# A change to a kernel

A Trainium2 kernel in raw Bass. Each change is traced through the code before it is run; then its result is given, and at the end why.

## The inputs

From the reference program:

~~~python
kernel_name = 'mk_decoder_postln_d2_seqx_r4_792e1f'
~~~

The reference program's inputs, by name, type and shape:

~~~text
x: float32 [8, 256, 256]
ctx_768: float32 [8, 256, 192]
L0_attn_W_qkv: float32 [256, 768]
L0_attn_b_qkv: float32 [768]
L0_attn_W_vconv: float32 [256, 3]
L0_xattn_Wv: float32 [128, 256]
L0_xattn_bv: float32 [128]
L0_xattn_Wt: float32 [128, 192]
L0_xattn_bt: float32 [128]
L0_ffn_w1_w: float32 [1024, 256]
L0_ffn_w1_s: float32 [1024]
L0_ffn_w2_w: float32 [1024, 256]
L0_ffn_w2_s: float32 [1024]
L0_ffn_h1_w: float32 [1024, 1024]
L0_ffn_h1_s: float32 [1024]
L0_ffn_h2_w: float32 [1024, 1024]
L0_ffn_h2_s: float32 [1024]
L0_ffn_w3_w: float32 [256, 1024]
L0_ffn_w3_s: float32 [256]
L1_attn_Wqkv: float32 [768, 256]
L1_attn_bqkv: float32 [768]
L1_attn_Wout: float32 [256, 256]
L1_attn_bout: float32 [256]
L1_attn_proj: float32 [16, 16, 64]
L1_xattn_Wq: float32 [256, 256]
L1_xattn_bq: float32 [256]
L1_xattn_Wk: float32 [192, 256]
L1_xattn_bk: float32 [256]
L1_xattn_Wv: float32 [192, 256]
L1_xattn_bv: float32 [256]
L1_xattn_Wo: float32 [256, 256]
L1_xattn_bo: float32 [256]
L1_ffn_gate_w: float32 [256, 8]
L1_ffn_w1: float32 [8, 256, 1024]
L1_ffn_b1: float32 [8, 1024]
L1_ffn_w2: float32 [8, 1024, 256]
L1_ffn_b2: float32 [8, 256]
~~~

## The kernel

This version passes the check below. Parts that the changes do not touch are left out, as marked.

~~~python
from contextlib import ExitStack
import numpy as np
import concourse.bass as bass
from concourse import mybir
F32 = mybir.dt.float32
F32R = mybir.dt.float32r
U32 = mybir.dt.uint32
ALU = mybir.AluOpType
ACT = mybir.ActivationFunctionType
AX = mybir.AxisListType
P = 128
B, S, D = 8, 256, 256
DC = 192
TT = S // P
NT = B * TT
KC = D // P
CK = DC // 2
HID = 1024
FC = HID // P
NH, DH, M = 16, 16, 64
NE = 8
SB = 512
NSB = B * S // SB
BPS = SB // S
# ... lines 25 to 28 left out
CW = 1024
TOPK = 2
BT = 256
XPB = B * S // BT
NBK = (TOPK * B * S - NE) // BT + NE
NONE = 1 << 20
# ... lines 35 to 40 stand in the diff
AHEAD = 2
W1C, W2C = KC * HID + FC, FC * D + D
def f(ap):
    return ap.bitcast(F32)
class Line:
    def __init__(self, e, own):
        self.e, self.own, self.n, self.met = e, own, 0, {}
    def wait_ge(self, sem, value):
        if value > self.met.get(id(sem), 0):
            self.e.wait_ge(sem, value)
            self.met[id(sem)] = value
    def mark(self, made):
        made.then_inc(self.own, 1)
        self.n += 1
    def wait_own(self):
        self.wait_ge(self.own, self.n)
class Use:
    def __init__(self, bank, filled, full, drained, turn):
        self.ap, self.filled, self.full, self.drained, self.turn = bank, filled, full, drained, turn
        self.done = turn + 1
def in_rounds(items):
    order = []
    for n, (first, prio, name, args, at) in enumerate(items):
        for step, r in enumerate(range(at) if isinstance(at, int) else at):
            order.append((first + r, prio if isinstance(prio, int) else prio[step], first, n, name, step, args))
    return [x[4:] for x in sorted(order)]
def ab_steps():
    items = [(0, 0, "X", (0,), 1), (5, 0, "RC", (), 1), (0, 0, "WQ", (), 1)]
    items += [(max(0, b - 2), 0, "X", (b,), 1) for b in range(1, B)]
    items += [(4, 0, "P0", (), 1)]
# ... lines 71 to 76 stand in the diff
    for b in range(B):
        d = 4 + PAIRS * b
        e = d + 18
        items.append((d - 4, 5, "XT", (b,), 1))
        items.append((d - 2, 5, "DPRE", (b,), (0, 0, 2)))
        items += [(d - 1 + 2 * i, (3, 2, 4, 3), "QUAD", (b, i), (0, 1, 1, 3)) for i in range(QUADS)]
        items += [(d + 5 + 4 * c, 5, "DDR", (b, c), 1) for c in range(KC)]
        items.append((d + 10, 5, "DFIN", (b,), 4))
        items.append((e - 6, 5, "EPRE", (b,), (0, 1, 2, 7)))
        items += [(e + p, (0, 1, 2), "PAIR", (b, p), (0, 2, 4)) for p in range(PAIRS)]
        items += [(e + 8 + 4 * c, 5, "EDR", (b, c), 1) for c in range(KC)]
        items.append((e + 13, 5, "EFIN", (b,), (0, 1, 2, 4, 4, 5, 7, 8)))
    return in_rounds(items)
# ... lines 90 to 94 left out
def bank_order():
    every, low, held, upper, wide = range(8), range(6), range(6, 8), range(4, 8), range(8, 10)
    out = []
    takes = {("A", 0): "vqk", ("A", 1): "scu", ("A", 2): "p", ("A", 3): "o", ("A", 5): "x",
# ... lines 99 to 107 stand in the diff
        if name == "XT":
            out.append((("C", "x", *args), upper))
        elif name == "DPRE":
            out.append((("D", "qkv"[step], *args), upper))
        elif name == "QUAD" and step == 0:
            out.append((("D", "f", *args), wide))
        elif name == "QUAD" and step < 3:
            out.append((("D", "s", *args, step - 1), wide))
        elif name == "QUAD":
            out.append((("D", "a", *args), upper))
        elif name in ("DDR", "EDR"):
# ... lines 119 to 127 left out
        elif name in ("DFIN", "EFIN"):
# ... lines 129 to 139 left out
def build(nc, a, out):
    ctx, mid, early, late = ExitStack(), ExitStack(), ExitStack(), ExitStack()
    first_pieces, dw_scope, part, fpart, cpart = (ExitStack() for _ in range(5))
    with ctx:
        def sem(name):
            return ctx.enter_context(nc.semaphore(name))
        def sb(name, shape, dt=F32, scope=ctx, side="left"):
            return scope.enter_context(nc.sbuf_tensor(name, shape, dt, side=side))
        def hilo(name, shape, scope, side="left"):
            return [sb(f"{name}_{n}", shape, F32R, scope, side) for n in ("hi", "lo")]
        def ring(n, make):
            return [make(i) for i in range(n)]
        psum = ctx.enter_context(nc.psum_tensor("bank", [P, 8 * 512], F32))
        banks = [psum[:, i * 512:(i + 1) * 512] for i in range(8)] + [psum[:, i * 1024:(i + 1) * 1024] for i in range(2)]
        filled, drained = [sem(f"filled{i}") for i in range(10)], [sem(f"drained{i}") for i in range(10)]
        fills, turns, nth, use, turns_before = [0] * 10, [0] * 10, {}, {}, {}
# ... lines 156 to 172 left out
        before = sb("before", [P, P], F32R)
# ... lines 174 to 183 left out
        xt_hi = sb("xt_hi", [P, KC, B * S], F32R, mid)
        xt_lo = sb("xt_lo", [P, KC, B * S], F32R, mid)
        resid = ring(3, lambda i: sb(f"resid{i}", [P, TT, D], F32, mid))
        ctx_raw = ring(2, lambda i: sb(f"ctx_raw{i}", [CK, 2, S], F32, mid))
        ctx_t = ring(2, lambda i: hilo(f"ctx{i}", [CK, 2, S], mid))
# ... lines 189 to 193 left out
        slot_codes = nc.dram_tensor("slot_codes", (NE * B * S + BT, 1), U32, kind="Internal").ap()
        def xt(b):
            return [(xt_hi[:, k, b * S:(b + 1) * S], xt_lo[:, k, b * S:(b + 1) * S]) for k in range(KC)]
# ... lines 197 to 209 stand in the diff
        uT = ring(2, lambda i: sb(f"uT{i}", [P, KC, S], F32, early))
        cT = ring(2, lambda i: sb(f"cT{i}", [P, KC, S], F32, early))
        utok = ring(2, lambda i: sb(f"utok{i}", [P, TT, D], F32, early))
        ctok = ring(2, lambda i: sb(f"ctok{i}", [P, TT, D], F32, early))
        prob_a = ring(2, lambda i: sb(f"probA{i}", [P, 3 * P], F32, early))
# ... lines 215 to 227 stand in the diff
        l_ctx, l_piece = ring(2, lambda i: sem(f"l_ctx{i}")), ring(3, lambda i: sem(f"l_piece{i}"))
        l_rt, w_empty = sem("l_rt"), sem("w_empty")
        s_xdve, s_xpool, s_wqkv, s_bw, s_before = sem("xdve"), sem("xpool"), sem("wqkv"), sem("bw"), sem("before")
# ... lines 231 to 233 left out
        s_piece = sem("piece")
        scale_a = float(D) ** -0.5
        def third(w, k):
# ... lines 237 to 250 stand in the diff
        xe = [sbp(f"xe_{n}", [P, KC, S], F32R) for n in ("hi", "lo")]
        v_d = sbp("v_d", [P, TT, NH, 32])
        v_e = ring(2, lambda i: sbp(f"v_e{i}", [P, TT, NH, 32]))
# ... lines 254 to 256 left out
        cT2 = {k: [sbp(f"ctxT_{k}_{n}", [P, KC, S], F32R) for n in ("hi", "lo")] for k in "DE"}
        eq, ek = hilo("eq", [P, KC, D], part, "right"), hilo("ek", [CK, 2, D], part, "right")
        ev, eo = hilo("ev", [CK, 2, D], part, "right"), hilo("eo", [P, KC, D], part, "right")
# ... lines 260 to 292 left out
        sbf = lambda name, shape, dt=F32: sb(name, shape, dt, fpart, "right")
# ... lines 294 to 308 left out
        ycs = [sb(f"yc{b}", [P, TOPK, TT, D], F32, cpart, "right") for b in range(B)]
# ... lines 310 to 318 left out
        def product(pe, o, pairs, start=True, stop=True):
            n = len(pairs)
            for i, ((sh, sl), (mh, ml)) in enumerate(pairs):
                pe.e.matmul(o, sl, mh, start=start and i == 0, stop=False)
                pe.e.matmul(o, sh, ml, start=False, stop=False)
                made = pe.e.matmul(o, sh, mh, start=False, stop=stop and i == n - 1)
            return made
# ... lines 326 to 350 left out
        def ln_scale(dve, fam, b):
            _, mv, rstd = ln[fam][b % 2]
            dve.wait_ge(s_pow[fam], b + 1)
            dve.e.scalar_tensor_tensor(out=mv[:, :, 0], in0=mv[:, :, 0], scalar=-1.0, in1=rstd[:, :], op0=ALU.mult,
                                       op1=ALU.mult).then_inc(s_scale[fam], 1)
# ... lines 356 to 363 left out
        def ln_pe(pe, fam, b):
# ... lines 365 to 367 left out
            pe.wait_ge(u.drained, u.turn)
            transposes(pe, quarters(u.ap, x_tok[:, b * TT:(b + 1) * TT, :])).then_inc(u.filled, 1)
        def ln_hi(act, fam, b, hi):
            u = use[fam, "x", b]
            act.wait_ge(u.filled, u.full)
            act.e.activation(hi, u.ap[:, :].rearrange("p (c t) -> p c t", c=KC), ACT.Identity).then_inc(s_xhi[fam], 1)
        def ln_lo(dve, fam, b, hi, lo):
            u = use[fam, "x", b]
            dve.wait_ge(s_xhi[fam], b + 1)
            dve.e.tensor_tensor(lo, u.ap[:, :].rearrange("p (c t) -> p c t", c=KC), f(hi), ALU.subtract).then_inc(u.drained, 1)
# ... lines 378 to 381 left out
        def wait_xt(line, stage, b):
            u = use[stage, "x", b]
            line.wait_ge(u.drained, u.done)
# ... lines 385 to 421 left out
        def pool_program(pool):
            def split(pair, raw, done):
                pool.mark(pool.e.tensor_scalar(pair[0], raw, 1.0, 0.0, ALU.mult, ALU.add))
                pool.wait_own()
                pool.e.tensor_tensor(pair[1], raw, f(pair[0]), ALU.subtract).then_inc(done, 1)
            def piece(m):
                pool.wait_ge(l_piece[m % 3], 16 * (m // 3 + 1))
                if m >= 3:
                    old = piece_done(m - 3)
                    pool.wait_ge(old.filled, old.full)
                split([w[:, :] for w in wpiece[m % 3]], wraw[m % 3][:, :], s_piece)
# ... lines 433 to 442 left out
            for name, step, args in AB:
                if name == "X" and args[0] >= 2:
                    b, = args
                    pool.wait_ge(l_xt[b % 2], 16 * (b // 2 + 1))
                    split([x[:, :, b * S:(b + 1) * S] for x in (xt_hi, xt_lo)], xraw[b % 2][:, :, :], s_xpool)
                elif name == "RC":
                    pool.e.memset(f(ones_r[:, :]), 1.0).then_inc(s_rtmem, 1)
                    pool.e.memset(f(seen[:, :]), 0.0).then_inc(s_rtmem, 1)
# ... lines 451 to 456 stand in the diff
                        split([w[:, :, :] for w in pair], staged(1 - i, a[src]), s_bw)
                elif name == "A":
                    b, = args
                    if step == 0:
# ... lines 461 to 466 left out
                        for c in range(KC):
                            pool.e.tensor_scalar(uT[b % 2][:, c, :], vpad[b % 2][:, c, 2:S + 2], wconv[:, c, 2:3], 1.0,
                                                 ALU.mult, ALU.mult).then_inc(s_u, 1)
                    elif step == 3:
                        ln_pow(pool, "A", b)
                elif name == "B":
# ... lines 473 to 475 left out
                    elif step == 2:
                        u = use["B", "n", b]
                        pool.wait_ge(u.drained, u.done)
# ... lines 479 to 488 stand in the diff
                            ln_pow(pool, "C", b)
            for b in range(B - BPS, B):
                ln_pow(pool, "C", b)
            def add_bias(stage, b, bo, l_bo, n_bo):
                before_it = "C" if stage == "D" else "D"
# ... lines 494 to 508 left out
            for name, step, args in DE:
# ... lines 510 to 523 left out
                elif name == "EPRE" and step < 3:
# ... lines 525 to 528 left out
                    pool.e.tensor_tensor(qk_lo[:, :, :], qk_raw[:, :, :], f(qk_hi[:, :, :]), ALU.subtract).then_inc(s_qklo, 1)
# ... lines 530 to 573 left out
            def split_w(n):
                pool.wait_ge(s_w2hi, n + 1)
                pool.e.tensor_tensor(w2[n % 6][1][:, 1, :], w2_cols(*divmod(n, NQ))[:, 1, :], f(w2[n % 6][0][:, 1, :]),
                                     ALU.subtract).then_inc(s_w2lp, 1)
# ... lines 578 to 607 left out
        def sync_program(sp):
            def load(dst, src, done):
                sp.e.dma_start(dst, src).then_inc(done, 16)
            def piece(m):
                if m >= 3:
                    sp.wait_ge(s_piece, m - 2)
                load(wraw[m % 3][:, :], a["C_w"][m % NPIECE], l_piece[m % 3])
            for name, step, args in AB:
                if name == "X":
                    b, = args
                    if b >= 2:
                        sp.wait_ge(*((s_xdve, b - 1) if b < 4 else (s_xpool, b - 3)))
# ... lines 620 to 627 left out
                elif name == "WQ":
                    load(mask_a[:, :], a["mask_a"], l_mask)
                    load(b_bias[:, :], a["B_b"], l_ident)
                elif name == "WB":
                    load(staged(1, a["B_wv"]), a["B_wv"], l_stage[1])
# ... lines 633 to 638 stand in the diff
                    load(gw_raw[:, :, :], a["gate_w"], l_rt)
                    load(iota8[:, :], a["iota8"], l_rt)
                    load(codes[:, :, :], a["codes"], l_rt)
                    load(block_no[:, :], a["block_no"], l_rt)
                    load(row_no[:, :], a["row_no"], l_rt)
                    sp.wait_ge(s_bw, 1)
                    load(staging[1][:, 0:P], a["before"], l_stage[1])
                    sp.wait_ge(s_none, 1)
                    load(slot_codes.rearrange("(p n) one -> p (n one)", p=P), none_t[:, :], w_empty)
                elif name == "B" and step == 0:
# ... lines 649 to 657 stand in the diff
                    sp.wait_ge(s_bw, 2)
                    load(staged(0, a["D_w"]), a["D_w"], l_stage[0])
            sp.wait_ge(s_before, 1)
            load(staged(1, a["E_wq"]), a["E_wq"], l_stage[1])
            last = use["C", "y", B - 1]
            sp.wait_ge(last.drained, last.done)
# ... lines 664 to 668 left out
            sp.wait_ge(s_dw, 1)
# ... lines 670 to 674 left out
            sp.wait_ge(s_ew, 1)
            load(staged(1, a["E_wk"]), a["E_wk"], l_stage[1])
            sp.wait_ge(s_dwo, 1)
            load(staged(0, a["E_wv"]), a["E_wv"], l_stage[0])
            sp.wait_ge(s_ew, 2)
            load(staged(1, a["E_wo"]), a["E_wo"], l_stage[1])
            def stack_heads(b, which):
                n, held = 2 * b + which, split_qk[b % 2][which]
                sp.wait_ge(l_qk[b % 2], 16 * 2 * (b // 2))
                for part, (src, done) in enumerate(((qk_hi, s_qkhi), (qk_lo, s_qklo))):
                    sp.wait_ge(done, n + 1)
# ... lines 686 to 689 left out
                sp.wait_ge(w_qk[which], 16 * 8 * (b + 1))
                if b >= 2:
                    old = use["E", "s", b - 2, PAIRS - 1]
                    sp.wait_ge(old.filled, old.full)
                load(f((q_e if which else k_e)[b % 2]).rearrange("p j s -> p (j s)"),
                     held.rearrange("i r (d j) s -> (i r d) (j s)", j=4), l_qk[b % 2])
            for name, step, args in DE:
                b = args[0]
                if name == "EPRE" and step == 0:
                    sp.wait_ge(s_ctx, B + b - 1)
# ... lines 700 to 702 left out
                elif name == "EFIN" and step == 4:
                    sp.wait_ge(s_x["E"], b + 1)
                    load(x_rows[b * S:(b + 1) * S, :].rearrange("(t p) d -> p t d", p=P), x_tok[:, b * TT:(b + 1) * TT, :], w_rows[b % 2])
            for i in range(3):
                sp.wait_ge(w_y[i], 16 * BR * len(range(i, NBK, 3)))
# ... lines 708 to 710 left out
            for name, step, (b,) in GS:
                if step == 2:
                    sp.wait_ge(s_x["C"], B + b + 1)
                    load(out[b * TT:(b + 1) * TT].rearrange("t p d -> p t d"), x_tok[:, b * TT:(b + 1) * TT, :], w_out)
            sp.wait_ge(w_out, 16 * B)
            sp.wait_ge(w_empty, 16)
            for i in range(2):
# ... lines 718 to 723 stand in the diff
                    ub = {k: use["A", k, b] for k in "qkvscupo"}
                    if step == 0:
                        wait_x(pe, b)
                        for n, k in enumerate("vqk"):
                            u = ub[k]
                            hi, lo = (third(w, k) for w in wqkv)
                            pe.wait_ge(s_wqkv, n + 1)
                            pe.wait_ge(u.drained, u.turn)
                            for c in range(KC):
                                col = slice(c * P, (c + 1) * P)
                                made = product(pe, u.ap[:, c * S:(c + 1) * S],
                                               [((hi[:, i, col], lo[:, i, col]), x) for i, x in enumerate(xt(b))])
                            made.then_inc(u.filled, 1)
                    elif step == 1:
# ... lines 738 to 742 left out
                        pe.wait_ge(u.drained, u.turn)
# ... lines 744 to 752 left out
                        for u, src in ((ub["c"], cT[b % 2]), (ub["u"], uT[b % 2])):
                            pe.wait_ge(u.drained, u.turn)
                            transposes(pe, [(u.ap[:, t * D + c * P:t * D + (c + 1) * P], src[:, c, t * P:(t + 1) * P])
                                            for t in range(TT) for c in range(KC)]).then_inc(u.filled, 1)
                    elif step == 2:
                        u = ub["p"]
                        pe.wait_ge(ub["s"].drained, ub["s"].done)
                        pe.wait_ge(u.drained, u.turn)
                        transposes(pe, [(u.ap[:, j * P:(j + 1) * P], prob_a[b % 2][:, j * P:(j + 1) * P])
                                        for j in range(3)]).then_inc(u.filled, 1)
                    elif step == 3:
# ... lines 764 to 766 left out
                        pe.wait_ge(u.drained, u.turn)
# ... lines 768 to 775 left out
                elif name == "B":
                    b, = args
                    uv, ud = use["B", "v", b], use["B", "d", b]
                    if step == 1:
                        wait_xt(pe, "A", b)
                        pe.wait_ge(s_bw, 2)
                        pe.wait_ge(uv.drained, uv.turn)
# ... lines 783 to 787 left out
                    elif step == 2:
# ... lines 789 to 791 left out
                        pe.wait_ge(u.drained, u.turn)
# ... lines 793 to 798 left out
                    elif step == 4:
                        u = use["B", "r", b]
                        pe.wait_ge(s_dg, b + 1)
                        pe.wait_ge(u.drained, u.turn)
                        for t in range(TT):
                            made = pe.e.matmul(u.ap[:, t * P:(t + 1) * P], ones[:, :], dgt[b % 2][:, t, :], start=True, stop=True)
                        made.then_inc(u.filled, 1)
                        pe.wait_ge(ud.drained, ud.turn)
                        for t in range(TT):
                            made = pe.e.matmul(ud.ap[:, t * S:(t + 1) * S], vt[b % 4][:, 0, t * P:(t + 1) * P], vt[b % 4][:, 1, :],
                                               start=True, stop=True)
# ... lines 810 to 833 stand in the diff
                        m = s * NPIECE + 4 + layer * FC + o
                        wh, wl = wpiece[m % 3]
                        u = use["C", "h", s, layer, o]
                        pe.wait_ge(s_piece, m + 1)
                        pe.wait_ge(u.drained, u.turn)
                        for k in range(FC):
                            pe.wait_ge(s_hid, (s * 3 + layer) * FC + k + 1)
                            made = product(pe, u.ap[:, :], [((wh[:, k * P:(k + 1) * P], wl[:, k * P:(k + 1) * P]),
                                                             (xh[:, k, :], xl[:, k, :]))], k == 0, k == FC - 1)
                        made.then_inc(u.filled, 1)
                xh, xl = hid[0]
                m = s * NPIECE + NPIECE - 2
                for bi, b in enumerate(seqs):
                    u = use["C", "y", b]
                    pe.wait_ge(u.drained, u.turn)
                    for t in range(TT):
                        c0 = bi * S + t * P
                        for k in range(FC):
                            wh, wl = wpiece[(m + k // 4) % 3]
                            w0 = (k % 4) * D
                            pe.wait_ge(s_piece, m + k // 4 + 1)
                            pe.wait_ge(s_hid, (s * 3 + 2) * FC + k + 1)
# ... lines 856 to 859 left out
            def drain_heads(stage, b, c):
                u, last = use[stage, "t", b, c], use[stage, "a", b, 2 * c + 1]
                pe.wait_ge(last.drained, last.done)
                pe.wait_ge(u.drained, u.turn)
                into = u.ap[:, :].rearrange("p (t q h) -> p t q h", t=TT, q=2)
                transposes(pe, [(into[:, t, q], acc[stage][:, q, t * P:(t + 1) * P]) for t in range(TT) for q in range(2)]).then_inc(u.filled, 1)
            def finish(stage, step, b, wo, s_wo, n_wo):
                uc, uo = use[stage, "c", b], use[stage, "o", b]
                if step == 0:
                    last = use[stage, "t", b, KC - 1]
                    pe.wait_ge(last.drained, last.done)
                    pe.wait_ge(uc.drained, uc.turn)
                    transposes(pe, quarters(uc.ap, ctok2[stage])).then_inc(uc.filled, 1)
                elif step == 1:
                    hi, lo = cT2[stage]
                    pe.wait_ge(uc.drained, uc.done)
                    pe.wait_ge(s_wo, n_wo)
                    pe.wait_ge(uo.drained, uo.turn)
# ... lines 878 to 886 left out
            for name, step, args in DE:
                if name == "XT":
                    ln_pe(pe, "C", *args)
                elif name == "DPRE":
                    b, = args
                    u = use["D", "qkv"[step], b]
                    wait_xt(pe, "C", b)
                    pe.wait_ge(s_dw, 1)
                    pe.wait_ge(u.drained, u.turn)
# ... lines 896 to 908 left out
                elif name == "QUAD" and step == 0:
# ... lines 910 to 914 left out
                    pe.wait_ge(u.drained, u.turn)
# ... lines 916 to 921 left out
                elif name == "QUAD" and step < 3:
# ... lines 923 to 926 left out
                    pe.wait_ge(u.drained, u.turn)
# ... lines 928 to 933 left out
                elif name == "QUAD":
# ... lines 935 to 940 left out
                    pe.wait_ge(u.drained, u.turn)
# ... lines 942 to 951 left out
                elif name == "EPRE" and step:
# ... lines 953 to 961 left out
                    pe.wait_ge(u.drained, u.turn)
                    for j in range(2):
                        cols = slice(j * P, (j + 1) * P)
# ... lines 965 to 977 left out
                elif name == "PAIR" and step == 0:
# ... lines 979 to 981 left out
                    pe.wait_ge(u.drained, u.turn)
# ... lines 983 to 989 left out
                elif name == "PAIR" and step == 1:
# ... lines 991 to 993 left out
                    for i in range(2):
                        u = use["E", "p", b, p, i]
                        pe.wait_ge(u.drained, u.turn)
# ... lines 997 to 999 left out
                elif name == "PAIR" and args[1] % 2:
# ... lines 1001 to 1004 left out
                    pe.wait_ge(u.drained, u.turn)
# ... lines 1006 to 1014 left out
                elif name == "EFIN":
                    b, = args
                    finish("E", step, b, eo, s_ew, 4)
                    if step == 5:
# ... lines 1019 to 1021 left out
                        pe.wait_ge(u.drained, u.turn)
# ... lines 1023 to 1027 left out
                    elif step == 7:
# ... lines 1029 to 1033 left out
                        pe.wait_ge(u.drained, u.turn)
# ... lines 1035 to 1045 left out
            pe.wait_ge(u.drained, u.turn)
# ... lines 1047 to 1049 left out
            pe.wait_ge(u.drained, u.turn)
            transposes(pe, [(u.ap[:, t * NBK:(t + 1) * NBK], block_codes_f[:, t * P:(t + 1) * P]) for t in range(BR)]).then_inc(u.filled, 1)
            def block_x(j):
                u = use["F", "x", j]
                pe.wait_ge(l_xg[j % 4], 16 * BR * (j // 4 + 1))
                pe.wait_ge(u.drained, u.turn)
# ... lines 1056 to 1058 left out
            for name, step, (j, q) in FS:
                n = j * NQ + q
                if step == 0:
# ... lines 1062 to 1067 left out
                    pe.wait_ge(u.drained, u.turn)
# ... lines 1069 to 1073 left out
                elif step == 2:
                    (gh_h, gh_l), (h2, l2) = gh[n % 4], w2[n % 6]
                    u = use["F", "y", j]
                    if q == 0:
                        pe.wait_ge(u.drained, u.turn)
# ... lines 1079 to 1081 left out
                    for i in range(PAIR):
                        fc = q * PAIR + i
                        for t in range(BR):
                            st = slice(t * P, (t + 1) * P)
                            for k, (hh, ww) in enumerate(((gh_l, h2), (gh_h, l2), (gh_h, h2))):
                                made = pe.e.matmul(u.ap[:, t * D:(t + 1) * D], hh[:, i, st], ww[:, i, :],
                                                   start=fc == 0 and k == 0 and t == 0, stop=fc == FC - 1 and k == 2,
# ... lines 1089 to 1094 stand in the diff
                if name == "A":
                    b, = args
                    ub = {k: use["A", k, b] for k in "qkvscupo"}
                    if step == 0:
# ... lines 1099 to 1144 left out
                elif name == "B":
# ... lines 1146 to 1162 left out
                    elif step == 3:
# ... lines 1164 to 1168 left out
                        for t in range(TT):
                            made = act.e.activation(dgt[b % 2][:, t, :], ident[:, :], ACT.Identity, scale=rn[b % 4][:, TT + t:TT + t + 1])
                        made.then_inc(s_dg, 1)
                    elif step == 4:
# ... lines 1173 to 1175 left out
                        for t in range(TT):
                            made = act.e.activation(rec[b % 2][:, t, :], u.ap[:, 0:S], ACT.Identity, scale=rn[b % 4][:, t:t + 1])
                        made.then_inc(u.drained, 1)
                    elif step == 5:
# ... lines 1180 to 1198 stand in the diff
                        act.wait_ge(u.filled, u.full)
                        act.wait_ge(s_hid, (s * 3 + 1 + layer) * FC + o - 1)
                        act.e.activation(hf[o % 2][:, :], u.ap[:, :], ACT.Gelu, scale=scl[:, 2 + layer, o:o + 1]).then_inc(u.drained, 1)
            def keep_sums(stage, b, i):
                u = use[stage, "a", b, i]
                act.wait_ge(u.filled, u.full)
                if b or i >= 2:
                    old = use[stage, "t", *divmod(b * KC + i // 2 - 1, KC)]
# ... lines 1207 to 1219 left out
            for name, step, args in DE:
# ... lines 1221 to 1272 left out
                elif name == "PAIR" and step == 1:
# ... lines 1274 to 1279 left out
                    for i in range(2):
                        u = use["E", "p", b, p, i]
                        act.wait_ge(u.filled, u.full)
                        act.e.activation(prob_e[n % 3][:, i, :, :], u.ap[:, :].rearrange("p (k s) -> p k s", k=TT), ACT.Exp,
                                         scale=scale_e).then_inc(u.drained, 1)
# ... lines 1285 to 1339 left out
            for name, step, (b,) in GS:
                if step == 2:
                    ln_apply(act, "C", B + b, x_tok[:, b * TT:(b + 1) * TT, :])
        def vector_program(dve):
            def x_split(b):
                raw = xraw[b % 2]
                hi, lo = (x[:, :, b * S:(b + 1) * S] for x in (xt_hi, xt_lo))
                dve.wait_ge(l_xt[b % 2], 16 * (b // 2 + 1))
                dve.mark(dve.e.tensor_copy(hi, raw[:, :, :]))
                dve.wait_own()
                dve.e.tensor_tensor(lo, raw[:, :, :], f(hi), ALU.subtract).then_inc(s_xdve, 1)
            def w_split(pair, raw, done):
# ... lines 1352 to 1357 stand in the diff
                elif name == "WQ":
                    for n, k in enumerate("vqk"):
                        dve.wait_ge(l_wqkv[n], 16)
# ... lines 1361 to 1364 left out
                elif name == "A":
# ... lines 1366 to 1382 left out
                    elif step == 1:
# ... lines 1384 to 1388 left out
                        dve.e.tensor_scalar(nmx, mx, -scale_a, None, ALU.mult).then_inc(s_nm, 1)
                    elif step == 2:
# ... lines 1391 to 1396 left out
                        dve.e.scalar_tensor_tensor(out=ndiag_a[b % 2][:, :, :], in0=u.ap[:, :].rearrange("p (t k) -> p t k", t=TT)[:, :, 0:P],
                                                   scalar=-1.0, in1=ident[:, None, :].to_broadcast([P, TT, P]), op0=ALU.mult,
                                                   op1=ALU.mult).then_inc(u.drained, 1)
# ... lines 1400 to 1417 left out
                elif name == "B":
# ... lines 1419 to 1424 left out
                    elif step == 4:
# ... lines 1426 to 1428 left out
                        dve.e.scalar_tensor_tensor(out=recb[:, :, :], in0=recb[:, :, :], scalar=1e8,
                                                   in1=ud.ap[:, :].rearrange("p (t s) -> p t s", t=TT), op0=ALU.min,
                                                   op1=ALU.mult).then_inc(ud.drained, 1)
# ... lines 1432 to 1434 left out
                        dve.mark(dve.e.tensor_tensor(r[:, :, :], recb[:, :, :], x_tok[:, b * TT:(b + 1) * TT, :], ALU.add))
                        ln_stats(dve, "B", b, r)
                    elif step == 5:
# ... lines 1438 to 1472 stand in the diff
                if s == 0:
                    dve.wait_ge(l_stage[0], 32)
                    w_split([w[:, :, :] for w in dw], staged(0, a["D_w"]), s_dw)
                for b in seqs:
                    u, r = use["C", "y", b], resid[b % 3]
                    dve.wait_ge(u.filled, u.full)
                    dve.wait_ge(s_x["C"], b - 2)
                    for t in range(TT):
                        made = dve.e.tensor_tensor(r[:, t, :], u.ap[:, t * D:(t + 1) * D], s3b[:, :], ALU.mult)
# ... lines 1482 to 1517 left out
            def finish(stage, step, b):
                if step == 0:
                    u = use[stage, "c", b]
                    dve.wait_ge(s_cthi[stage], b + 1)
                    hi, lo = cT2[stage]
                    dve.e.tensor_tensor(lo[:, :, :], u.ap[:, :].rearrange("p (c s) -> p c s", c=KC), f(hi[:, :, :]),
                                        ALU.subtract).then_inc(u.drained, 1)
                elif step == 1:
# ... lines 1526 to 1528 left out
                    dve.wait_ge(s_x["C"], B)
# ... lines 1530 to 1536 left out
            for name, step, args in DE:
# ... lines 1538 to 1545 left out
                elif name == "QUAD" and step in (1, 2):
# ... lines 1547 to 1552 left out
                    dve.e.tensor_tensor(aw[n % 4][:, :, :], u.ap[:, :].rearrange("p (g s) -> p g s", g=2)[:, :, 0:3 * P],
                                        mask_d[:, None, :].to_broadcast([P, 2, 3 * P]), ALU.mult).then_inc(u.drained, 1)
# ... lines 1555 to 1565 left out
                elif name == "PAIR" and step == 0:
# ... lines 1567 to 1579 left out
                    dve.e.scalar_tensor_tensor(out=shift_e[n % 3][:, :, :], in0=scores, scalar=-lim,
                                               in1=top[:, :, None].to_broadcast([P, 2 * TT, S]), op0=ALU.max,
                                               op1=ALU.subtract).then_inc(u.drained, 1)
                elif name == "EFIN":
# ... lines 1584 to 1622 left out
                    elif step == 7:
# ... lines 1624 to 1635 left out
                        dve.e.scalar_tensor_tensor(out=slot[b % 2][:, :, :], in0=idf[:, :, 0:TOPK], scalar=float(B * S),
                                                   in1=rank[:, :, 0:TOPK], op0=ALU.mult, op1=ALU.add).then_inc(s_slot, 1)
# ... lines 1638 to 1671 left out
            dve.e.tensor_scalar(wrow_i[:, :], expert_of[:, :], float(P), row_no[:, 0:1], ALU.mult, ALU.add).then_inc(s_fw, 1)
# ... lines 1673 to 1684 left out
            def split_w(n):
                j, q = divmod(n, NQ)
                dve.wait_ge(s_w1hi, n + 1)
                dve.e.tensor_tensor(w1[n % 4][1][:, :, :], w1_cols(j, q), f(w1[n % 4][0][:, :, :]), ALU.subtract).then_inc(s_w1lo, 1)
                dve.wait_ge(s_w2hi, n + 1)
                dve.e.tensor_tensor(w2[n % 6][1][:, 0, :], w2_cols(j, q)[:, 0, :], f(w2[n % 6][0][:, 0, :]),
                                    ALU.subtract).then_inc(s_w2lo, 1)
            def block_x(j):
                u = use["F", "x", j]
                dve.wait_ge(s_xghi, j + 1)
                dve.e.tensor_tensor(xgt[j % 2][1][:, :, :], u.ap[:, :].rearrange("p (c t) -> p c t", c=KC), f(xgt[j % 2][0][:, :, :]),
                                    ALU.subtract).then_inc(u.drained, 1)
# ... lines 1697 to 1699 left out
            for name, step, (j, q) in FS:
                n = j * NQ + q
                if step == 0:
# ... lines 1703 to 1712 left out
                    dve.e.tensor_tensor(lo[:, :, :], src, f(hi[:, :, :]), ALU.subtract).then_inc(s_gh, 1)
                elif step == 2 and q == NQ - 1:
# ... lines 1715 to 1717 left out
                    dve.e.tensor_tensor(ysb[j % 3][:, :, :], u.ap[:, :].rearrange("p (t d) -> p t d", t=BR),
                                        w2raw[j % 4][:, None, FC * D:W2C].to_broadcast([P, BR, D]), ALU.add).then_inc(u.drained, 1)
# ... lines 1720 to 1750 left out
def kernel(**inputs):
# ... lines 1752 to 1756 left out
    def cols(v):
# ... lines 1758 to 1820 left out
~~~

## The check

Each version is built for the chip and then run in the instruction-level simulator with its race detector on. The run must end, and the outputs must be finite and agree with the reference within bounds. A version can fail by a data race, a semaphore race, a deadlock, NaN or inf, wrong values, a read of memory that it has not written, or a refusal by the build. The simulator fills memory that was never written with NaN and refuses most reads of bytes that still belong to an earlier tile.

## Change 1, to the kernel above

~~~diff
--- before.py
+++ after.py
@@ -35,6 +35,7 @@
 PAIRS = NH // 2
 QUADS = NH // 4
 NPIECE = 2 * KC + 2 * FC + 2
+GPIECE = 5
 BR = BT // P
 PAIR = 2
 NQ = FC // PAIR
@@ -71,6 +72,8 @@
     items += [(1 + b, 1, "A", (b,), 6) for b in range(B)]
     items += [(2, 0, "WB", (), 1)]
     items += [(6 + b, 0, "B", (b,), 7) for b in range(B)]
+    items += [(11 + 2 * (m - 1), 5, "PC", (m,), 1) for m in range(1, GPIECE)]
+    items += [(12 + o, 6, "G", (o,), 1) for o in range(FC)]
     return in_rounds(items)
 def de_steps():
     items = [(0, 5, "CN", (b,), 1) for b in range(B - BPS, B)]
@@ -99,9 +102,11 @@
              ("B", 1): "v", ("B", 2): "n", ("B", 4): "rd", ("B", 6): "x"}
     for name, step, args in AB:
         out += [((name, k, *args), every) for k in takes.get((name, step), "")]
+        if name == "G":
+            out += [(("C", "g", 0, *args, mat), every) for mat in range(2)]
     for s in range(NSB):
-        for n in range(4):
-            out += [(("C", "g", s, 2 * n + oo, mat), every) for oo in range(2) for mat in range(2)]
+        if s:
+            out += [(("C", "g", s, o, mat), every) for o in range(FC) for mat in range(2)]
         out += [(("C", "h", s, layer, o), every) for layer in range(2) for o in range(FC)]
         out += [(("C", "y", b), every) for b in range(s * BPS, (s + 1) * BPS)]
     for name, step, args in DE:
@@ -197,13 +202,18 @@
         def staged(i, source):
             n = int(np.prod(source.shape[1:]))
             return staging[i][0:source.shape[0], 0:n].rearrange("p (a b) -> p a b", a=source.shape[1])
+        wv_b, wt_b = hilo("bwv", [P, KC, P], early), hilo("bwt", [CK, 2, P], early)
+        b_bias = sb("b_bias", [P, 2], F32, early)
+        vt = ring(4, lambda i: sb(f"vt{i}", [P, 2, S], F32, early))
+        sq = ring(2, lambda i: sb(f"sq{i}", [P, 2, S], F32, early))
+        rn = ring(4, lambda i: sb(f"rn{i}", [P, 4], F32, early))
+        dgt = ring(2, lambda i: sb(f"dgt{i}", [P, TT, P], F32, early))
+        rec = ring(2, lambda i: sb(f"recB{i}", [P, TT, S], F32, early))
         xraw = ring(2, lambda i: sb(f"xraw{i}", [P, KC, S], F32, early))
         wqkv = hilo("wqkv", [P, KC, 3 * D], early)
         mask_a = sb("mask_a", [P, P], F32, early)
         bqkv = sb("bqkv", [P, 6], F32, early)
         wconv = sb("wconv", [P, KC, 3], F32, early)
-        wraw = ring(3, lambda i: sb(f"wraw{i}", [P, CW], F32, first_pieces, "right"))
-        wpiece = [hilo("wpiece0", [P, CW], first_pieces, "right")]
         qa = ring(2, lambda i: sb(f"qa{i}", [P, KC, S], F32, early))
         ka = ring(2, lambda i: sb(f"ka{i}", [P, KC, S], F32, early))
         vpad = ring(2, lambda i: sb(f"vpad{i}", [P, KC, S + 2], F32, early))
@@ -215,13 +225,12 @@
         probt_a = ring(2, lambda i: sb(f"probTA{i}", [P, 3 * P], F32, early))
         small_a = ring(3, lambda i: sb(f"smallA{i}", [P, 16], F32, early))
         ndiag_a = ring(2, lambda i: sb(f"ndiagA{i}", [P, TT, P], F32, early))
-        wv_b, wt_b = hilo("bwv", [P, KC, P], early), hilo("bwt", [CK, 2, P], early)
-        b_bias = sb("b_bias", [P, 2], F32, early)
-        vt = ring(4, lambda i: sb(f"vt{i}", [P, 2, S], F32, early))
-        sq = ring(2, lambda i: sb(f"sq{i}", [P, 2, S], F32, early))
-        rn = ring(4, lambda i: sb(f"rn{i}", [P, 4], F32, early))
-        dgt = ring(2, lambda i: sb(f"dgt{i}", [P, TT, P], F32, early))
-        rec = ring(2, lambda i: sb(f"recB{i}", [P, TT, S], F32, early))
+        wraw = ring(3, lambda i: sb(f"wraw{i}", [P, CW], F32, late, "right"))
+        wpiece = ring(3, lambda i: hilo(f"wpiece{i}", [P, CW], late, "right"))
+        hf = ring(2, lambda i: sb(f"hf{i}", [P, SB], F32, late, "right"))
+        sg = ring(2, lambda i: sb(f"sg{i}", [P, SB], F32, late, "right"))
+        scl = sb("ffn_scales", [P, 4, FC], F32, late, "right")
+        s3b = sb("ffn_s3", [P, D], F32, late, "right")
         early.close()
         l_ident, l_ab, l_mask, l_wqkv = sem("l_ident"), sem("l_ab"), sem("l_mask"), ring(3, lambda i: sem(f"l_wqkv{i}"))
         l_xt, l_x, l_stage = ring(2, lambda i: sem(f"l_xt{i}")), ring(2, lambda i: sem(f"l_x{i}")), ring(2, lambda i: sem(f"l_stage{i}"))
@@ -237,14 +246,8 @@
             n = "qkv".index(k) * D
             return w[:, :, n:n + D]
         dw = hilo("dw", [P, KC, 3 * D], dw_scope)
-        wpiece += [hilo(f"wpiece{n}", [P, CW], late, "right") for n in (1, 2)]
         hid = ring(2, lambda i: hilo(f"hid{i}", [P, FC, SB], late, "right"))
-        hf = ring(2, lambda i: sb(f"hf{i}", [P, SB], F32, late, "right"))
-        sg = ring(2, lambda i: sb(f"sg{i}", [P, SB], F32, late, "right"))
-        scl = sb("ffn_scales", [P, 4, FC], F32, late, "right")
-        s3b = sb("ffn_s3", [P, D], F32, late, "right")
         late.close()
-        first_pieces.close()
         l_ffn, s_hid, s_dw = sem("l_ffn"), sem("hid"), sem("dw")
         sbp = lambda name, shape, dt=F32: sb(name, shape, dt, part, "right")
         xd = [sbp(f"xd_{n}", [P, KC, S], F32R) for n in ("hi", "lo")]
@@ -451,6 +454,8 @@
                     pool.e.memset(none_t[:, :], NONE).then_inc(s_none, 1)
                 elif name == "P0":
                     piece(0)
+                elif name == "PC":
+                    piece(*args)
                 elif name == "WB":
                     for i, (pair, src) in enumerate(((wv_b, "B_wv"), (wt_b, "B_wt"))):
                         pool.wait_ge(l_stage[1 - i], 16)
@@ -479,10 +484,9 @@
                         pool.e.tensor_tensor(rn[b % 4][:, :], rn[b % 4][:, :], minus_half[:, :], ALU.pow).then_inc(s_rn, 1)
                     elif step == 4:
                         ln_pow(pool, "B", b)
-            wait_xt(pool, "B", B - 1)
             for s in range(NSB):
                 for n in range(NPIECE):
-                    if s or n:
+                    if s or n >= GPIECE:
                         piece(s * NPIECE + n)
                     if s and n == 1:
                         for b in range((s - 1) * BPS, s * BPS):
@@ -633,6 +637,8 @@
                     sp.wait_ge(s_wqkv, 3)
                     load(staged(0, a["B_wt"]), a["B_wt"], l_stage[0])
                 elif name == "P0":
+                    load(scl[:, :, :], a["C_s"], l_ffn)
+                    load(s3b[:, :], a["C_s3"], l_ffn)
                     for m in range(3):
                         piece(m)
                 elif name == "RC":
@@ -649,9 +655,6 @@
                     b, = args
                     sp.wait_ge(s_ctx, b - 1)
                     load(ctx_raw[b % 2][:, :, :], a["ctxT"][:, :, b * S:(b + 1) * S], l_ctx[b % 2])
-            wait_xt(sp, "B", B - 1)
-            load(scl[:, :, :], a["C_s"], l_ffn)
-            load(s3b[:, :], a["C_s3"], l_ffn)
             for m in range(3, NSB * NPIECE):
                 piece(m)
                 if m == NPIECE:
@@ -718,6 +721,18 @@
                 sp.wait_ge(w_rows[i], 16 * B // 2)
                 sp.wait_ge(w_codes[i], 16 * 4 * (B // 2))
         def tensor_program(pe):
+            def gate(s, o):
+                wh, wl = wpiece[(s * NPIECE + o // 2) % 3]
+                pe.wait_ge(s_piece, s * NPIECE + o // 2 + 1)
+                for mat in range(2):
+                    u = use["C", "g", s, o, mat]
+                    terms = []
+                    for k in range(KC):
+                        c0 = ((mat * 2 + o % 2) * KC + k) * P
+                        terms.append(((wh[:, c0:c0 + P], wl[:, c0:c0 + P]),
+                                      (xt_hi[:, k, s * SB:(s + 1) * SB], xt_lo[:, k, s * SB:(s + 1) * SB])))
+                    pe.wait_ge(u.drained, u.turn)
+                    product(pe, u.ap[:, :], terms).then_inc(u.filled, 1)
             for name, step, args in AB:
                 if name == "A":
                     b, = args
@@ -810,24 +825,17 @@
                         made.then_inc(ud.filled, 1)
                     elif step == 6:
                         ln_pe(pe, "B", b)
+                elif name == "G":
+                    for b in range(BPS):
+                        wait_xt(pe, "B", b)
+                    gate(0, *args)
             for s in range(NSB):
-                cols = slice(s * SB, (s + 1) * SB)
                 seqs = range(s * BPS, (s + 1) * BPS)
-                x_in = [(xt_hi[:, k, cols], xt_lo[:, k, cols]) for k in range(KC)]
-                for b in seqs:
-                    wait_xt(pe, "B", b)
-                for n in range(4):
-                    wh, wl = wpiece[(s * NPIECE + n) % 3]
-                    pe.wait_ge(s_piece, s * NPIECE + n + 1)
-                    for oo in range(2):
-                        for mat in range(2):
-                            u = use["C", "g", s, 2 * n + oo, mat]
-                            terms = []
-                            for k in range(KC):
-                                c0 = ((mat * 2 + oo) * KC + k) * P
-                                terms.append(((wh[:, c0:c0 + P], wl[:, c0:c0 + P]), x_in[k]))
-                            pe.wait_ge(u.drained, u.turn)
-                            product(pe, u.ap[:, :], terms).then_inc(u.filled, 1)
+                if s:
+                    for b in seqs:
+                        wait_xt(pe, "B", b)
+                    for o in range(FC):
+                        gate(s, o)
                 for layer in range(2):
                     xh, xl = hid[layer]
                     for o in range(FC):
@@ -1089,6 +1097,14 @@
                                                    skip_group_check=True)
                     made.then_inc(s_y, 1)
         def scalar_program(act):
+            def gate(s, o):
+                u = use["C", "g", s, o, 0]
+                act.wait_ge(l_ffn, 32)
+                act.wait_ge(u.filled, u.full)
+                if o >= 2 or s:
+                    old = use["C", "g", *divmod(s * FC + o - 2, FC), 1]
+                    act.wait_ge(old.drained, old.done)
+                act.e.activation(sg[o % 2][:, :], u.ap[:, :], ACT.Silu, scale=scl[:, 0, o:o + 1]).then_inc(u.drained, 1)
             act.wait_ge(s_const, 1)
             act.e.activation(small_a[0][:, 8:12], minus_half[:, :], ACT.Exp)
             for name, step, args in AB:
@@ -1180,19 +1196,14 @@
                         ln_apply(act, "B", b, resid[2])
                     elif step == 6:
                         ln_hi(act, "B", b, xt_part(xt_hi, b))
+                elif name == "G":
+                    gate(0, *args)
             for s in range(NSB):
-                act.wait_ge(l_ffn, 32)
-                for n in range(4):
-                    for b in range((s - 1) * BPS, s * BPS) if s and n == 0 else ():
+                if s:
+                    for b in range((s - 1) * BPS, s * BPS):
                         ln_apply(act, "C", b, resid[b % 3])
-                    for oo in range(2):
-                        o = 2 * n + oo
-                        u = use["C", "g", s, o, 0]
-                        act.wait_ge(u.filled, u.full)
-                        if o >= 2 or s:
-                            old = use["C", "g", *divmod(s * FC + o - 2, FC), 1]
-                            act.wait_ge(old.drained, old.done)
-                        act.e.activation(sg[o % 2][:, :], u.ap[:, :], ACT.Silu, scale=scl[:, 0, o:o + 1]).then_inc(u.drained, 1)
+                    for o in range(FC):
+                        gate(s, o)
                 for layer in range(2):
                     for o in range(FC):
                         u = use["C", "h", s, layer, o]
@@ -1352,6 +1363,28 @@
                 dve.mark(dve.e.tensor_copy(pair[0], raw))
                 dve.wait_own()
                 dve.e.tensor_tensor(pair[1], raw, f(pair[0]), ALU.subtract).then_inc(done, 1)
+            def into_hidden(s, part, o, done):
+                hi, lo = hid[part % 2]
+                if part == 1:
+                    old = use["C", "h", s - 1, 1, FC - 1] if s else None
+                elif part == 2:
+                    old = use["C", "h", s, 0, FC - 1]
+                else:
+                    old = use["C", "y", s * BPS - 1] if s else None
+                if old:
+                    dve.wait_ge(old.filled, old.full)
+                dve.wait_ge(done.drained, done.done)
+                dve.mark(dve.e.tensor_copy(hi[:, o, :], hf[o % 2][:, :]))
+                dve.wait_own()
+                dve.e.tensor_tensor(lo[:, o, :], hf[o % 2][:, :], f(hi[:, o, :]), ALU.subtract).then_inc(s_hid, 1)
+            def gate(s, o):
+                gated, up = use["C", "g", s, o, 0], use["C", "g", s, o, 1]
+                dve.wait_ge(l_ffn, 32)
+                dve.wait_ge(up.filled, up.full)
+                dve.wait_ge(gated.drained, gated.done)
+                dve.e.scalar_tensor_tensor(out=hf[o % 2][:, :], in0=up.ap[:, :], scalar=scl[:, 1, o:o + 1], in1=sg[o % 2][:, :],
+                                           op0=ALU.mult, op1=ALU.mult).then_inc(up.drained, 1)
+                into_hidden(s, 0, o, up)
             for name, step, args in AB:
                 if name == "X" and args[0] < 2:
                     x_split(*args)
@@ -1438,35 +1471,16 @@
                         ln_scale(dve, "B", b)
                     elif step == 6:
                         ln_lo(dve, "B", b, xt_part(xt_hi, b), xt_part(xt_lo, b))
-            def into_hidden(s, part, o, done):
-                hi, lo = hid[part % 2]
-                if part == 1:
-                    old = use["C", "h", s - 1, 1, FC - 1] if s else None
-                elif part == 2:
-                    old = use["C", "h", s, 0, FC - 1]
-                else:
-                    old = use["C", "y", s * BPS - 1] if s else None
-                if old:
-                    dve.wait_ge(old.filled, old.full)
-                dve.wait_ge(done.drained, done.done)
-                dve.mark(dve.e.tensor_copy(hi[:, o, :], hf[o % 2][:, :]))
-                dve.wait_own()
-                dve.e.tensor_tensor(lo[:, o, :], hf[o % 2][:, :], f(hi[:, o, :]), ALU.subtract).then_inc(s_hid, 1)
+                elif name == "G":
+                    gate(0, *args)
             wait_xt(dve, "B", B - 1)
             for s in range(NSB):
                 seqs = range(s * BPS, (s + 1) * BPS)
-                dve.wait_ge(l_ffn, 32)
-                for n in range(4):
-                    for b in range((s - 1) * BPS, s * BPS) if s and n == 0 else ():
+                if s:
+                    for b in range((s - 1) * BPS, s * BPS):
                         ln_scale(dve, "C", b)
-                    for oo in range(2):
-                        o = 2 * n + oo
-                        gate, up = use["C", "g", s, o, 0], use["C", "g", s, o, 1]
-                        dve.wait_ge(up.filled, up.full)
-                        dve.wait_ge(gate.drained, gate.done)
-                        dve.e.scalar_tensor_tensor(out=hf[o % 2][:, :], in0=up.ap[:, :], scalar=scl[:, 1, o:o + 1], in1=sg[o % 2][:, :],
-                                                   op0=ALU.mult, op1=ALU.mult).then_inc(up.drained, 1)
-                        into_hidden(s, 0, o, up)
+                    for o in range(FC):
+                        gate(s, o)
                 for layer in range(2):
                     for o in range(FC):
                         into_hidden(s, 1 + layer, o, use["C", "h", s, layer, o])
~~~

### Trace

1. Hunks in the diff's order.
   - `GPIECE = 5`: a constant.
   - `ab_steps`: adds "PC" items (m = 1..4) and "G" items (o = 0..7).
   - `bank_order`: the s = 0 gate uses `("C","g",0,o,mat)` move to the "G" items; s > 0 keeps a flat loop.
   - Early allocations: the B buffers move ahead of `xraw`; `wraw`, `wpiece`, `hf`, `sg`, `scl`, `s3b` are allocated on the right before `early.close()`; `first_pieces.close()` goes.
   - Pool: "PC" calls `piece`; `wait_xt(pool, "B", B - 1)` goes; the later loop starts at n = 5 for s = 0.
   - Sync: the `scl`/`s3b` loads move to "P0"; `wait_xt(sp, "B", B - 1)` goes.
   - PE, scalar and vector: each gets a `gate(s, o)`, called from "G" and from the s > 0 loop.

2. Gate order over the banks. Old order: n in 0..3, oo in 0..1, mat in 0..1, so o = 2n + oo = 0..7. The new `for o in range(FC) for mat in range(2)` gives the same sequence. The weight column was `((mat * 2 + oo) * KC + k) * P` and is now `((mat * 2 + o % 2) * KC + k) * P`; the piece was s * NPIECE + n and is now s * NPIECE + o // 2. For o = 5 these are piece 2 and oo = 1 both ways. The arithmetic is unchanged.

3. Pieces. NPIECE = 2*2 + 2*8 + 2 = 22. Pool splits piece 0 at "P0", pieces 1..4 at "PC", and 5..21 in the loop by `if s or n >= GPIECE`. No piece is missed or split twice. Rounds for "PC" are 11 + 2(m - 1): m = 1 at 11, 2 at 13, 3 at 15, 4 at 17. The first gate of each piece is at o = 0, 2, 4, 6, in rounds 12, 14, 16, 18. Piece 3 reuses slot 0 and waits for `piece_done(0)`; that helper's body is left out, but the last gate on piece 0 is o = 1, in round 13, before round 15. Piece 4 needs the end of piece 1, o = 3 in round 15, before round 17. On the printed rounds the supply keeps ahead of its readers.

4. Loads. Sync loads pieces 0, 1, 2 at "P0", and 3 onwards after its AB loop, each behind `sp.wait_ge(s_piece, m - 2)`. Could `scl` arrive after its reader? Both scalar and vector gates wait `l_ffn` for 32, and the two loads give 16 each. Only the full count is waited for, which is how the Trainium skill's page "DMA: Bandwidth & Descriptors" says that all data has landed. That closes.

5. Space and overlap. The right side before `early.close()` holds `wraw` 3 * 4096, `wpiece` 6 * 4096, `hf` 4096, `sg` 4096, `scl` 128 and `s3b` 1024: 46208 bytes, against 20480 before. The left total includes omitted allocations, so whether it still fits cannot be formed. `hid[0]` (32768 bytes) follows on the right after `early.close()`, and may lie over the last early buffers, now the A ones. A for b = 7 has steps in rounds 8..13. The printed PE reads of early A tiles include `prob_a` at step 2 (round 10), and the o use of step 3 falls in round 11. The first `hid` write is "G" o = 0 in round 12, after `up.filled` from PE. The exact addresses rest on unseen lines, so this is left as a possible hazard without a failure shown.

6. `dw` on the left now starts where `wv_b`, `wt_b`, `b_bias` and `vt` lie: 12288 bytes. Its DVE write stands after `wait_xt(dve, "B", B - 1)`, which follows PE's last transposes for B and hence PE's reads of `vt`. The printed order protects it.

7. Now the wait inside "G" on PE:
   `for b in range(BPS): wait_xt(pe, "B", b)` then `gate(0, *args)`.
   BPS = SB // S = 512 // 256 = 2, so each "G" waits for b = 0 and b = 1. Question: have both been produced earlier in PE's own program when o = 0 is reached?

8. Rounds by hand. `in_rounds` puts step r of an item at `first + r` and sorts by (round, prio, ...). `(6 + b, 0, "B", (b,), 7)` gives b = 0 steps 0..6 in rounds 6..12, and b = 1 in rounds 7..13. `(12 + o, 6, "G", (o,), 1)` gives o = 0 in round 12.
   - Key of B, b = 0, step 6: (12, 0, ...), before G 0.
   - Key of G, o = 0: (12, 6, ...).
   - Key of B, b = 1, step 6: (13, 0, ...), after G 0.
   So in `for name, step, args in AB`, PE meets G 0 before step 6 of sequence 1.

9. Who makes the value for b = 1? `wait_xt` waits `u.drained` for `u.done` with `u = use["B", "x", 1]`. That use is taken by `("B", 6): "x"`, filled by `ln_pe(pe, "B", 1)` under `elif step == 6`, split by `ln_hi` in scalar and drained by `ln_lo` in vector, whose `.then_inc(u.drained, 1)` is the increment. `ln_hi` waits `u.filled`, and only PE's transposes give that. Those transposes stand behind G 0 in PE's instruction stream, and the stream's wait blocks whatever follows it.

10. Could the wait be met by some other use of the same bank? `self.done = turn + 1`, and the turns follow the order built by `bank_order`, which walks the same AB order. The use of B, x, 1 needs its own drain to bring the count from turn to turn + 1. Later uses of the bank are filled by PE too, behind the same blocked wait, and earlier uses count at most up to turn. `Line.wait_ge` skips a wait only if PE has already met that value on the semaphore, which it cannot have. Nothing releases it.

11. Could the other engines go on without PE? DVE's step 6 for b = 1 waits `s_xhi["B"]` at 2; scalar waits `u.filled` of that use. Scalar in fact reaches its own G 0 first and waits `u.filled` of the gate, which PE also gives only after the blocked wait. The loop closes on PE itself, on every schedule. In the old code the equivalent wait stood after the whole AB loop, where step 6 of every b had been issued.

12. Weighing. The self-wait of step 9 depends only on printed lines and on fixed rounds (13 against 12). The space question of step 5 could stop the build, but no printed total shows that it does, and the possible overlap of `hid[0]` with A tiles is reached only past the blocked point. The deadlock is the certain fault: the expected result is that PE hangs at the first "G" item, waiting for the normalised sequence 1 that it has yet to transpose.

Verdict before the run: it deadlocks (chance of passing: 3 in 100).

### Result

The version deadlocked.

~~~text
DeadlockException: Deadlock detected!
simulate(): machine quiescent with 11 timeline(s) still parked — deadlock:
  Core 0: PE waits for ACT, ACT waits for PE.
  Core 0: PE is stuck at I-792 (EventSemaphore, just before kernel.py:325): drained3 (Sem113) is 11 and must be >= 12. ACT I-10024 (Activation, kernel.py:1193) would add 1, but comes 36 instructions after I-9970, where ACT is stuck; 38 more instructions would add to it.
  Core 0: ACT is stuck at I-9970 (Activation, kernel.py:1107): filled1 (Sem101) is 11 and must be >= 12. PE I-798 (Matmult, kernel.py:327) would add 1, but comes 6 instructions after I-792, where PE is stuck; 39 more instructions would add to it.
  Core 0: DVE is stuck at I-12248 (EventSemaphore, just before kernel.py:1385): filled2 (Sem102) is 11 and must be >= 12. PE I-805 (Matmult, kernel.py:327) would add 1, but comes 12 instructions after I-792, where PE is stuck; 39 more instructions would add to it.
  Core 0: PL is stuck at I-15532 (TensorTensor, kernel.py:353): lnB_var (Sem125) i
~~~

## Trying a fix

Steps 7 to 11 found it: PE's I-792 needs drained3 at 12, but its supplier, ACT's I-10024 (line 1193), follows ACT's own gate, I-9970. Round 12 is the slip. Starting "G" in 13 puts step 6 of sequence 1 ahead everywhere; later gates stand after AB already.

~~~diff
--- before.py
+++ after.py
@@ -74,5 +74,5 @@
     items += [(6 + b, 0, "B", (b,), 7) for b in range(B)]
     items += [(11 + 2 * (m - 1), 5, "PC", (m,), 1) for m in range(1, GPIECE)]
-    items += [(12 + o, 6, "G", (o,), 1) for o in range(FC)]
+    items += [(13 + o, 6, "G", (o,), 1) for o in range(FC)]
     return in_rounds(items)
 def de_steps():
~~~

Key (13, 0) of B's step 6 for sequence 1 now precedes (13, 6) of the first gate on every engine. Pieces 3 and 4, in rounds 15 and 17, still follow gates 1 and 3, in 14 and 16. A's last step, round 13 with priority 1, also precedes the first write of hid[0]. The run stopped before the new overlaps were used, so a race or a bank turn in left-out lines remains the main risk. Chance of passing: 80 in 100.

The patched version passed the check.

The pass confirms that starting "G" in round 13 cures the cycle; it was not run on a chip. The gates stay inside the AB loop, each one round later. The first try misnames the supplier: line 1193 is `made = act.e.activation(rec[b % 2]...`, which drains an "r" use. The increment needed is `ln_lo`'s, on DVE, for sequence 1.

## Why change 1 failed

The rule comes from the code: a wait must not precede, in one engine's program, the instruction on which its increment depends, directly or through other engines. Before the change, the waits of `wait_xt(pe, "B", b)` for the gates stood after the whole AB loop, so every transpose for B had been issued. A chip would hang too: the Trainium skill's page "Debugging Trainium Hangs" lists unsatisfiable semaphore waits as a cause.

The trace in hindsight. Steps 7 to 9 decided it, and they hold; step 11 also foresaw ACT held on the gate's fill. Recounted: 46208 and 20480 bytes on the right, and piece rounds 11, 13, 15 and 17, which the patched version keeps. Step 5 rested on left-out lines for the space total and for the overlap of `hid[0]` with A buffers. The failing version was built and simulated, so space is settled. The patched version keeps that layout and ran with the race detector on, with the gates one round later, so such an overlap, if there is one, did no damage there; with the gates starting in round 12 the first `hid` write was never reached. Step 3 took `piece_done` from a left-out body, and the passing run shows no fault from it.

To carry over. When work is moved into a round-ordered schedule shared by all engines, compute the sort key of each moved wait and of the same engine's instruction that its increment depends on; the producer's key must come first for every sequence waited for, not only the first.
